# A change to a kernel

A Trainium2 kernel in raw Bass. Each change is traced through the code before it is run; then its result is given, and at the end why.

## The inputs

From the reference program:

~~~python
kernel_name = 'mk_adj_preln_d4_adj_r2_6fa247'
~~~

The reference program's inputs, by name, type and shape:

~~~text
x: float32 [128, 64, 256]
adj: bool [128, 64, 64]
L0_gnn_Wq: float32 [256, 256]
L0_gnn_bq: float32 [256]
L0_gnn_Wk: float32 [256, 256]
L0_gnn_bk: float32 [256]
L0_gnn_Wv: float32 [256, 256]
L0_gnn_bv: float32 [256]
L0_gnn_Wo: float32 [256, 256]
L0_gnn_bo: float32 [256]
L1_gnn_Wq: float32 [256, 256]
L1_gnn_Wk: float32 [256, 256]
L1_gnn_Wv: float32 [256, 256]
L1_gnn_Wo: float32 [256, 256]
L1_gnn_bo: float32 [256]
L2_gnn_W: float32 [4, 256, 256]
L2_gnn_bW: float32 [4, 256]
L2_gnn_attn: float32 [4, 256, 256]
L2_gnn_A_w: float32 [256, 1024]
L2_gnn_fc_w: float32 [256, 256]
L2_gnn_g1_w: float32 [256, 256]
L2_gnn_g2_w: float32 [256, 256]
L2_gnn_gbias: float32 [256]
L3_gnn_Wq: float32 [256, 256]
L3_gnn_Wk: float32 [256, 256]
L3_gnn_Wv: float32 [256, 256]
L3_gnn_Wo: float32 [256, 256]
L3_gnn_bo: float32 [256]
~~~

## The kernel

This version passes the check below. Parts that the changes do not touch are left out, as marked.

~~~python
from contextlib import ExitStack
import concourse.bass as bass
import numpy as np
from concourse import mybir
F32 = mybir.dt.float32
F32R = mybir.dt.float32r
BF16 = mybir.dt.bfloat16
U8 = mybir.dt.uint8
ALU = mybir.AluOpType
ACT = mybir.ActivationFunctionType
AX_X = mybir.AxisListType.X
P = 128
SQ = 64
D = 256
DC = D // P
NB = 4
TOK = NB * SQ
TT = TOK // P
H2 = 4
L2 = 3
LO = 32
RH = LO + H2
SLOTS = 2
EPS = 1e-5
MASKED = -1e30
ATT = [dict(layer=0, heads=8, mats=0, bias=1), dict(layer=1, heads=4, mats=4, bias=2),
       dict(layer=3, heads=4, mats=8, bias=3)]
M_G, M_W, M_A, M_FG, M_G2, MATS = 12, 16, 20, 24, 26, 27
R_WNAT, R_WT, R_ATT, R_AW, R_FCT, R_FCNAT, R_G1T, R_G2T, RAW = 12, 16, 20, 24, 28, 29, 30, 31, 32
C_ID, C_EYE, C_STATIC, C_ONES, C_SEL1, C_SEL2, C_SELAB, C_HALF, C_HEADS, C_RT, CST = 0, 128, 192, 384, 512, 640, 896, 898, 899, 768, 903
SPLITS = [(M_W, R_WT, 4), (0, 0, 4), (4, 4, 4), (8, 8, 4), (M_A, R_AW, 4), (M_FG, R_FCT, 1), (M_G2, R_G2T, 1)]
# ... lines 32 to 48 left out
    c[0:4, C_SEL1:C_SEL1 + P] = 0
    c[2:4, C_SEL1:C_SEL1 + P] = 1
    c[4:6, C_SEL2:C_SEL2 + P] = 1
    c[[0, 2, 4, 32], C_SELAB] = 1
    c[[1, 3, 5], C_SELAB + 1] = 1
    for part in (0, LO):
        rows = np.arange(part, part + H2)
        c[rows, C_HEADS + rows - part] = 1
        c[rows, C_RT:C_RT + P] = 1
    c[:, C_HALF] = -0.5
    return c
H_BANKS, O_BANKS, Y_BANKS = (0, 3), (2, 0), (2, 3)
E_BANKS, G_BANKS = (2, 3, 0, 1), (3, 1)
ORDER = {e: (66, (1,) * 111) for e in ("pe", "act", "dve", "pool")}
class Counts:
    def __init__(self, i, keep=lambda x: x):
        self.once = keep(i + 1)
        self.before = None if isinstance(i, int) and i == 0 else keep(i * 16)
        self.two = [keep(i * 2 + (n + 1)) for n in range(2)]
        self.four = [keep(i * 4 + (n + 1)) for n in range(4)]
        self.six = [keep(i * 6 + (n + 1)) for n in range(6)]
        self.eight = [keep(i * 8 + (n + 1)) for n in range(8)]
        self.att = [keep(i * 3 + (n + 1)) for n in range(3)]
        self.dma = keep(i * 16 + 16)
        self.dma2 = keep(i * 32 + 32)
def build(nc, x_in, adjq_in, adjt_in, mats_in, cols_in, rows_in, cst_in, out):
    GROUPS = x_in.shape[0] // TOK
    ITERS = GROUPS // SLOTS
# ... lines 77 to 81 left out
    with ctx:
        def sb(name, shape, dt, scope=ctx):
            return scope.enter_context(nc.sbuf_tensor(name, shape, dt))
        def sem(name):
            return ctx.enter_context(nc.semaphore(name))
        WHI = sb("w_hi", [P, MATS, DC, D], F32R)
        WLO = sb("w_lo", [P, MATS, DC, D], F32R)
        ROWS = sb("bias_rows", [SQ, H2 * D], F32R)
        SELR = sb("sel_rows", [P, 4, P], F32R)
        CF = sb("consts", [P, P + SQ + 1 + H2], F32)
        STATIC = sb("static_masks", [P, 3, SQ], BF16)
        COLS = sb("bias_cols", [P, 12], F32)
        CVEC = sb("c_vec", [P, DC, H2], F32)
        UVEC = sb("u_vec", [P, 2, DC, RH], F32R)
        S0 = sb("s0", [RH, 1], F32)
        IDENT = CF[:, 0:P]
        EYE = CF[:, P:P + SQ]
        HALF = CF[:, P + SQ:P + SQ + 1]
        HEADS = CF[0:RH, P + SQ + 1:P + SQ + 1 + H2]
        X, XN, HT, MASKA, MASKO, ADJ8, ADJT8, SMALL = ([] for _ in range(8))
# ... lines 102 to 110 left out
        STATS = [m[:, 0:12].rearrange("p (t c) -> p t c", t=TT) for m in SMALL]
        MV = [m[:, 12:16].rearrange("p (t c) -> p t c", t=TT) for m in SMALL]
        VE = [m[:, 16:18] for m in SMALL]
        RSTD = [m[:, 18:20] for m in SMALL]
        ROWMAX = [m[:, 20:36] for m in SMALL]
        ROWSUM = [m[:, 36:52] for m in SMALL]
        RECIP = [m[:, 52:68] for m in SMALL]
        scope = ExitStack()
        RAWM = sb("raw_mats", [P, RAW, DC, D], F32, scope)
        T1 = RAWM[:, R_WT:R_WT + H2, :, :]
        RAWR = sb("raw_rows", [SQ, H2 * D], F32, scope)
        RAWRH = HT[0][0:SQ, :, :, :].rearrange("p j c k -> p (j c k)")
        RAWC = sb("raw_consts", [P, CST], F32, scope)
        A1 = sb("attn_b", [P, DC, H2], F32, scope)
        S0M = sb("s0_matrix", [RH, H2], F32, scope)
        BPAD = sb("b_padded", [P, DC, RH], F32, scope)
        UPAD = sb("u_padded", [P, DC, RH], F32, scope)
# ... lines 128 to 142 left out
        WIDE, AT, F, RS, CT = ([] for _ in range(5))
# ... lines 144 to 150 left out
        PS = ctx.enter_context(nc.psum_tensor("ps", [P, 8, 512], F32))
        def bank(s, n):
            return PS[:, 4 * s + n, :]
        def o_view(s, c):
            return PS[:, 4 * s + O_BANKS[c]:4 * s + O_BANKS[c] + 2, 0:P].rearrange("p e (t q) -> p t e q", q=SQ)
        def e_view(s, part, oc, h):
            return WIDE[s][:, part, oc, :].rearrange("p (b h q) -> p b h q", h=H2, q=SQ)[:, :, h, :]
        def e_bank(s, b, oc):
            return bank(s, b)[:, oc * TOK:oc * TOK + TOK].rearrange("p (b q) -> p b q", q=SQ)
        def tanh_buf(s, t):
            return XN[s][:, :] if t == 0 else F[s][:, 0:512]
        ONCE = (["r_ps", "r_hi", "r_lo", "r4_ready", "hh_ready", "hl_ready",
                 "ha_sb", "x_ha", "hat_ps", "hat_hi", "hat_lo", "res2"])
        TWICE = ["diff", "gated", "s2_ps", "tanh", "at_f", "at_hi", "at_lo", "rs_ps", "rs_hi", "rs_lo", "g_ps", "gate_t", "masks"]
        FOUR = ["e_ps", "e_hi", "e_lo", "ah_ps", "ah_hi", "ah_lo", "hp_ps", "ct_hi", "ct_lo", "ha_mm"]
        NORM = ["bn", "var", "ve", "rstd", "xn_ready", "hT_ps", "hT_hi", "hT_lo"]
        ATTS = ["q_ps", "k_ps", "v_ps", "q_sb", "k_sb", "v_sb", "s_ps", "masked", "rowmax", "exp", "recip", "probs",
                 "pt_ps", "pt_sb", "o_ps", "oT_hi", "oT_lo", "y_ps", "res"]
        S = [{n: sem(f"{n}_{s}") for n in ONCE + TWICE + FOUR + NORM + ATTS + ["x_in", "adj_in", "adjT_in", "stored"]}
# ... lines 170 to 175 left out
        NORM_OF = (0, 1, 3, 2)
        def norm_count(a, v):
            return v.four[NORM_OF[a]]
        def units(a):
            first, blocks = ((0, 2), (4, 1), (6, 1))[a]
            return [(first + 2 * j + cj, 2 * j + cj, j, cj) for j in range(blocks) for cj in range(2)]
        def turned(a):
            us = units(a)
            return [us[0:2], us[2:4]] if len(us) == 4 else [us[0:1], us[1:2]]
        def norm_halves(a, v):
            return v.eight[2 * NORM_OF[a]:2 * NORM_OF[a] + 2]
        def att_steps(a):
            us = units(a)
            softmax = []
            for i in range(len(us) + 1):
                softmax += [("mask", a, u) for u in us[i:i + 1]] + [("max", a, u) for u in us[max(i - 1, 0):i]]
            return ([("bn", a, 0), ("bn", a, 1), ("stats", a, 0), ("norm", a, 0)] + [("masks", a, 0)] * (a == 0)
                    + [("turn", a, 0), ("turn", a, 1), ("q", a, 0), ("k", a, 0), ("v", a, 0)]
                    + [("scores", a, u) for u in us] + softmax + [("soft", a, u) for u in us]
                    + [("pt", a, 0), ("pt", a, 1), ("pv", a, 0), ("pv", a, 1), ("out", a, 0), ("out", a, 1)])
# ... lines 196 to 201 left out
        STEPS = att_steps(0) + att_steps(1) + L2_STEPS + att_steps(2)
# ... lines 203 to 206 left out
            def turn(first, now, before):
                done = 0
                for k in range(n):
                    step(0, STEPS[k], now)
                    for done in range(done + 1, done + merge[k] + 1):
                        if done > lag:
                            step(1, STEPS[done - lag - 1], now)
                        elif not first:
                            step(1, STEPS[n - lag + done - 1], before)
# ... lines 216 to 222 left out
        def alone(eng):
            eng.sem_inc(setup["waited"], 1)
        @block.sync
        def _(sp):
# ... lines 227 to 234 left out
            def load_x(s, g):
                sp.dma_start(X[s][:, :].rearrange("p (t d) -> p t d", t=TT), x_v[:, g, :, :]).then_inc(S[s]["x_in"], 16)
            def load_adj(s, g):
                for half in range(2):
                    sp.dma_start(ADJ8[s][SQ * half:SQ * half + SQ, :], adjq_v[:, g, :]).then_inc(S[s]["adj_in"], 16)
            def load_adjT(s, g):
                for e in range(2):
                    sp.dma_start(ADJT8[s][SQ * e:SQ * e + SQ, :, e, :], adjt_v[e, :, g, :, :]
                                 ).then_inc(S[s]["adjT_in"], 16)
# ... lines 244 to 247 left out
            def turn(s, g, gnext, now):
                if gnext is not None:
# ... lines 250 to 254 left out
                    load_adjT(s, gnext)
                sp.wait_ge(S[s]["res"], now.six[5])
                if gnext is not None:
                    alone(sp)
# ... lines 259 to 276 left out
            def step(s, what, v):
                k, a, i = what
                sm = S[s]
                if k == "stats":
                    n = norm_count(a, v)
                    pool.wait_ge(sm["ve"], n)
                    nc.gpsimd.tensor_tensor(RSTD[s], VE[s], HALF.broadcast_to([P, TT]), ALU.pow
                                            ).then_inc(sm["rstd"], 1)
                elif k == "r":
                    pool.wait_ge(sm["r_lo"], v.once)
                    nc.gpsimd.tensor_tensor(
                        R4[s][0:RH, :].rearrange("p (b h q) -> p b h q", h=H2, q=SQ),
                        RS[s][0:RH, 0:TOK].bitcast(F32).rearrange("p (b q) -> p b q", q=SQ).unsqueeze(2).broadcast_to([RH, NB, H2, SQ]),
                        HEADS.unsqueeze(1).unsqueeze(3).broadcast_to([RH, NB, H2, SQ]), ALU.mult
                        ).then_inc(sm["r4_ready"], 1)
                elif k == "hat" and i == 0:
                    pool.wait_ge(sm["ha_sb"], v.once)
                    nc.gpsimd.tensor_tensor(X[s][:, :], X[s][:, :], F[s][:, 0:512], ALU.add).then_inc(sm["x_ha"], 1)
# ... lines 295 to 297 left out
        def _(pe):
            def mm(o, lhsT, rhs, start, stop):
                return nc.tensor.matmul(o, lhsT, rhs, start=start, stop=stop, skip_group_check=True)
            def split3(o, terms, start=True, stop=True):
                n = 3 * len(terms)
                i = 0
                for lh, ll, rh, rl in terms:
                    for a, b in ((lh, rh), (lh, rl), (ll, rh)):
                        last = mm(o, a, b, start and i == 0, stop and i == n - 1)
                        i += 1
                return last
# ... lines 309 to 324 left out
            for h in range(H2):
                pe.wait_ge(setup["t1_sb"], h + 1)
                for ic in range(DC):
                    for c in range(DC):
                        last = mm(PS[:, h, ic * D:ic * D + D], RAWM[:, R_WNAT + h, c, ic * P:ic * P + P],
                                  T1[:, h, c, :], c == 0, c == DC - 1)
                last.then_inc(setup["g_ps"], 1)
            pe.wait_ge(raw_sems[5], 16)
            for ic in range(DC):
                for c in range(DC):
                    last = mm(PS[:, 5, ic * D:ic * D + D], RAWM[:, R_FCNAT, c, ic * P:ic * P + P],
                              RAWM[:, R_G1T, c, :], c == 0, c == DC - 1)
            last.then_inc(setup["g_ps"], 1)
            pe.wait_ge(setup["vec_sb"], 1)
            for h in range(H2):
# ... lines 340 to 353 left out
            pe.wait_ge(setup["vec_sb"], 3)
            pe.wait_ge(setup["rows"], 4)
            def transposed_h(s, a, c, v):
                for t in range(TT):
                    if c == 0:
                        pe.wait_ge(S[s]["xn_ready"], norm_halves(a, v)[t])
                    last = nc.tensor.transpose(bank(s, H_BANKS[c])[:, t * P:t * P + P],
                                               XN[s][:, t * D + c * P:t * D + c * P + P], IDENT)
                last.then_inc(S[s]["hT_ps"], 1)
            def features_out(s, o, m, oc, halves=None):
                for c in range(DC):
                    if halves:
                        pe.wait_ge(S[s]["hT_lo"], halves[c])
                    last = split3(o, [(WHI[:, m, c, oc * P:oc * P + P], WLO[:, m, c, oc * P:oc * P + P],
                                       HT[s][:, 0, c, :], HT[s][:, 1, c, :])], start=c == 0, stop=c == DC - 1)
                return last
            def tokens_out(o, actT, t, m, bias=None, start=True, ready=None, halves=()):
                for c in range(DC):
                    if ready is not None and t == 0:
                        pe.wait_ge(ready, halves[c])
                    last = split3(o, [(actT(0, c)[:, t * P:t * P + P], actT(1, c)[:, t * P:t * P + P],
                                       WHI[:, m, c, :], WLO[:, m, c, :])],
                                  start=start and c == 0, stop=bias is None and c == DC - 1)
                if bias is not None:
                    last = mm(o, SELR[0:SQ, 1, :], ROWS[:, bias * D:bias * D + D], False, True)
                return last
            def att(s, k, a, i, v):
                sm, L, n = S[s], ATT[a], v.att[a]
                hd = D // L["heads"]
                two = L["heads"] == 8
                if k == "turn":
                    transposed_h(s, a, i, v)
                elif k in ("q", "k"):
                    b = 1 if k == "q" else 2
                    for oc in range(DC):
# ... lines 389 to 413 left out
                elif k == "pt":
                    for u, _, j, cj in turned(a)[i]:
                        pe.wait_ge(sm["probs"], v.eight[u])
                        for at in range(cj * TOK, cj * TOK + TOK, P):
                            last = nc.tensor.transpose(bank(s, 1 - i)[:, at:at + P], PR[s][:, j, at:at + P], IDENT)
                    last.then_inc(sm["pt_ps"], 1)
                elif k == "pv":
                    if i == 0:
                        pe.wait_ge(sm["v_sb"], n)
                    pe.wait_ge(sm["pt_sb"], v.six[2 * a + (1 if two else i)])
                    alone(pe)
                    for h in range(i * L["heads"] // 2, (i + 1) * L["heads"] // 2):
                        r, half, blocks = h * hd % P, h % 2, 2 if two else 1
                        j, cj = h // 2 % blocks, h // 2 // blocks
                        for t in range(TT):
                            for e in range(2):
                                at = cj * 256 + t * P + half * SQ
                                last = mm(bank(s, O_BANKS[i] + e)[r:r + hd, t * SQ:t * SQ + SQ],
                                          V[s][SQ * e:SQ * e + SQ, t, h * hd:h * hd + hd],
                                          PTS[s][SQ * e:SQ * e + SQ, j, at:at + SQ], True, True)
                    last.then_inc(sm["o_ps"], 1)
                elif k == "out":
                    tokens_out(bank(s, Y_BANKS[i])[:, 0:D], lambda j, c: OT[s][:, j, c, :], i, L["mats"] + 3,
                               L["bias"], ready=sm["oT_lo"], halves=v.six[2 * a:]).then_inc(sm["y_ps"], 1)
            def l2(s, k, i, v):
                sm, n = S[s], v.once
                wide = lambda j, c: WIDE[s][:, j, c, :]
                ct = lambda h: (CT[s][:, 0, :], CT[s][:, 1, :]) if h % 2 == 0 else (AT[s][:, 0, 0, :], AT[s][:, 1, 0, :])
                if k == "turn":
                    transposed_h(s, L2, i, v)
                elif k == "r":
                    for c in range(DC):
                        pe.wait_ge(sm["hT_lo"], norm_halves(L2, v)[c])
                        last = split3(bank(s, 1)[0:RH, 0:TOK], [(UVEC[:, 0, c, :], UVEC[:, 1, c, :],
                                                                 HT[s][:, 0, c, :], HT[s][:, 1, c, :])],
                                      start=c == 0, stop=c == DC - 1)
                    last.then_inc(sm["r_ps"], 1)
                elif k == "e":
                    if i == H2 - 1:
                        pe.wait_ge(sm["r_lo"], n)
                    for oc in range(DC):
                        last = features_out(s, bank(s, E_BANKS[i])[:, oc * TOK:oc * TOK + TOK], M_G + i, oc)
                    last.then_inc(sm["e_ps"], 1)
                elif k == "s2":
                    o = bank(s, 2 + i)
                    for c in range(DC):
                        if i == 0:
                            pe.wait_ge(sm["e_lo"], v.eight[6 + c])
                        split3(o, [(HT[s][:, 0, c, i * P:i * P + P], HT[s][:, 1, c, i * P:i * P + P],
                                    wide(0, c)[:, i * 512:i * 512 + 512], wide(1, c)[:, i * 512:i * 512 + 512])],
                               start=c == 0, stop=False)
                    if i == 0:
                        pe.wait_ge(sm["r4_ready"], n)
                    mm(o, SELR[0:RH, 3, :], R4[s][0:RH, i * 512:i * 512 + 512], False, True
                       ).then_inc(sm["s2_ps"], 1)
                elif k == "a":
                    pe.wait_ge(sm["at_lo"], v.two[i])
                    for j in range(2):
                        last = mm(bank(s, i), SELR[:, 0, :], AT[s][:, j, i, :], j == 0, j == 1)
                    last.then_inc(sm["rs_ps"], 1)
                elif k == "ah":
                    for c in range(DC):
                        if i:
                            pe.wait_ge(sm["rs_lo"], v.two[c])
                        at = i * D + c * P
                        split3(bank(s, 2 * (1 - i) + c), [(CT[s][:, 0, at:at + P], CT[s][:, 1, at:at + P],
                                                           AT[s][:, 0, i, :], AT[s][:, 1, i, :])]
                               ).then_inc(sm["ah_ps"], 1)
                elif k == "hp":
                    part = lambda x: x.rearrange("p (b h q) -> p b h q", h=H2, q=SQ)[:, :, i, :]
                    for oc in range(DC):
                        o = bank(s, i % 2)[:, oc * TOK:oc * TOK + TOK]
                        for c in range(DC):
                            if i == 0 and oc == 0:
                                pe.wait_ge(sm["ah_lo"], v.four[2 + c])
                            split3(o, [(WHI[:, M_W + i, c, oc * P:oc * P + P], WLO[:, M_W + i, c, oc * P:oc * P + P],
                                        part(wide(0, c)), part(wide(1, c)))], start=c == 0, stop=False)
                        last = mm(o, ROWS[:, i * D + oc * P:i * D + oc * P + P], part(RS[s][:, :]), False, True)
                    last.then_inc(sm["hp_ps"], 1)
                elif k == "ha":
                    pe.wait_ge(sm["ct_lo"], v.four[i])
                    hi, lo = ct(i)
                    for t in range(TT):
                        for c in range(DC):
                            at = c * TOK + t * P
                            m = M_A + i
                            for j, (x, w) in enumerate(((hi, WHI), (hi, WLO), (lo, WHI))):
                                last = mm(bank(s, 2)[:, t * D:t * D + D], x[:, at:at + P], w[:, m, c, :],
                                          i == 0 and t == 0 and c == 0 and j == 0,
                                          i == H2 - 1 and t == TT - 1 and c == DC - 1 and j == 2)
                    last.then_inc(sm["ha_mm"], 1)
                elif k == "hf":
                    o = bank(s, G_BANKS[i])
                    split3(o, [(HT[s][:, 0, c, i * P:i * P + P], HT[s][:, 1, c, i * P:i * P + P],
                                WHI[:, M_FG:M_FG + 2, c, :], WLO[:, M_FG:M_FG + 2, c, :]) for c in range(DC)],
                           stop=False)
                    mm(o[:, D:2 * D], SELR[0:SQ, 2, :], ROWS[:, 0:D], False, False)
                elif k == "hat":
                    if i == 0:
                        pe.wait_ge(sm["ha_sb"], n)
                    for t in range(TT):
                        last = nc.tensor.transpose(bank(s, 2 * i)[:, t * P:t * P + P],
                                                   F[s][:, t * D + i * P:t * D + i * P + P], IDENT)
                    last.then_inc(sm["hat_ps"], 1)
                elif k == "g":
                    tokens_out(bank(s, G_BANKS[i])[:, D:2 * D], lambda j, c: CT[s][:, j, c * TOK:c * TOK + TOK], i,
                               M_G2, start=False, ready=sm["hat_lo"], halves=v.two).then_inc(sm["g_ps"], 1)
            def step(s, what, v):
                k, a, i = what
                if a == L2:
                    l2(s, k, i, v)
                else:
                    att(s, k, a, i, v)
            passes(pe, step, ORDER["pe"])
        @block.scalar
        def _(act):
            fn = nc.scalar.activation
            act.wait_ge(cst_ready, 48)
            fn(CF[:, 0:P + SQ], RAWC[:, C_ID:C_ID + P + SQ], ACT.Copy)
            fn(CF[:, P + SQ:P + SQ + 1 + H2], RAWC[:, C_HALF:C_HALF + 1 + H2], ACT.Copy).then_inc(setup["consts"], 1)
            fn(STATIC[:, :, :], RAWC[:, C_STATIC:C_STATIC + 3 * SQ], ACT.Copy)
            fn(SELR[:, :, :], RAWC[:, C_ONES:C_ONES + 4 * P], ACT.Copy).then_inc(setup["consts"], 1)
            fn(RAWRH[:, :], RAWR[:, :], ACT.Copy).then_inc(setup["rows"], 1)
            def split_hi(first, last):
                for m, r, k in SPLITS[first:last]:
                    act.wait_ge(raw_sems[max(r // 4 - 2, 0)], 48 if r < R_WNAT else 16)
                    fn(WHI[:, m:m + k, :, :], RAWM[:, r:r + k, :, :], ACT.Copy).then_inc(setup["w_hi"], 1)
            split_hi(0, 1)
            act.wait_ge(setup["w_lo"], 1)
            for h in range(H2):
                act.wait_ge(setup["t1_ps"], h + 1)
                fn(T1[:, h, :, :], PS[:, h, :], ACT.Copy).then_inc(setup["t1_sb"], 1)
            split_hi(1, 4)
            for n in range(H2 + 1):
                act.wait_ge(setup["g_ps"], n + 1)
                m, b = (M_G + n, n) if n < H2 else (M_FG + 1, 5)
                fn(WHI[:, m, :, :], PS[:, b, :], ACT.Copy).then_inc(setup["g_hi"], 1)
            split_hi(4, len(SPLITS))
            def h_hi(s, c, halves):
                act.wait_ge(S[s]["hT_ps"], halves[c])
                fn(HT[s][:, 0, c, :], bank(s, H_BANKS[c])[:, 0:TOK], ACT.Relu).then_inc(S[s]["hT_hi"], 1)
            def att(s, k, a, i, v):
                sm, n = S[s], v.att[a]
# ... lines 557 to 567 left out
                elif k == "v":
                    act.wait_ge(sm["v_ps"], n)
                    fn(V[s][:, :, :], bank(s, 3), ACT.Copy).then_inc(sm["v_sb"], 1)
                elif k == "max":
                    u, m, j, cj = i
                    act.wait_ge(sm["rowmax"], v.eight[u])
                    for b in range(NB):
                        at, row = (cj * NB + b) * SQ, m * NB + b
# ... lines 576 to 578 left out
                elif k == "pt":
                    act.wait_ge(sm["pt_ps"], v.six[2 * a + i])
                    us = turned(a)[i]
                    _, _, j, cj = us[0]
                    at = slice(cj * TOK, (cj + len(us)) * TOK)
                    fn(PTS[s][:, j, at], bank(s, 1 - i)[:, at], ACT.Copy).then_inc(sm["pt_sb"], 1)
                elif k == "pv":
                    act.wait_ge(sm["o_ps"], v.six[2 * a + i])
                    fn(OT[s][:, 0, i, :].rearrange("p (t e q) -> p t e q", t=TT, e=2), o_view(s, i), ACT.Copy
                       ).then_inc(sm["oT_hi"], 1)
            def l2(s, k, i, v):
                sm, n = S[s], v.once
                if k == "turn":
                    h_hi(s, i, norm_halves(L2, v))
                elif k == "h":
                    fn(CT[s][:, 0, :], XN[s][:, :], ACT.Relu).then_inc(sm["hh_ready"], 1)
                elif k == "r":
                    act.wait_ge(sm["r_ps"], n)
                    fn(RS[s][0:RH, 0:TOK], bank(s, 1)[0:RH, 0:TOK], ACT.Identity, bias=S0[:, :]
                       ).then_inc(sm["r_hi"], 1)
                elif k == "e":
                    act.wait_ge(sm["e_ps"], v.four[i])
                    for oc in range(DC):
                        last = fn(e_view(s, 0, oc, i), e_bank(s, E_BANKS[i], oc), ACT.Identity,
                                  bias=CVEC[:, oc, i:i + 1])
                    last.then_inc(sm["e_hi"], 1)
                elif k == "s2":
                    if i == 0:
                        act.wait_ge(sm["hl_ready"], n)
                    act.wait_ge(sm["s2_ps"], v.two[i])
                    fn(tanh_buf(s, i), bank(s, 2 + i), ACT.Tanh).then_inc(sm["tanh"], 1)
                elif k == "a":
                    act.wait_ge(sm["at_f"], v.two[i])
                    fn(AT[s][:, 0, i, :], tanh_buf(s, i), ACT.Copy).then_inc(sm["at_hi"], 1)
                    act.wait_ge(sm["rs_ps"], v.two[i])
                    fn(RS[s][:, i * 512:i * 512 + 512], bank(s, i)[0:SQ, :], ACT.Copy).then_inc(sm["rs_hi"], 1)
                elif k == "ah":
                    for c in range(DC):
                        act.wait_ge(sm["ah_ps"], v.four[2 * i + c])
                        fn(WIDE[s][:, 0, c, i * 512:i * 512 + 512], bank(s, 2 * (1 - i) + c), ACT.Copy
                           ).then_inc(sm["ah_hi"], 1)
                elif k == "hp":
                    act.wait_ge(sm["hp_ps"], v.four[i])
                    if i >= 2:
                        act.wait_ge(sm["ha_mm"], v.four[i - 2])
                    fn(CT[s][:, 0, :] if i % 2 == 0 else AT[s][:, 0, 0, :], bank(s, i % 2), ACT.Relu
                       ).then_inc(sm["ct_hi"], 1)
                elif k == "ha" and i == H2 - 1:
                    act.wait_ge(sm["ha_mm"], v.four[i])
                    fn(F[s][:, 0:512], bank(s, 2), ACT.Copy).then_inc(sm["ha_sb"], 1)
                elif k == "hat":
                    act.wait_ge(sm["hat_ps"], v.two[i])
                    at = slice(i * TOK, i * TOK + TOK)
                    fn(CT[s][:, 0, at], bank(s, 2 * i)[:, 0:TOK], ACT.Copy).then_inc(sm["hat_hi"], 1)
                elif k == "g":
                    act.wait_ge(sm["g_ps"], v.two[i])
                    fn(XN[s][:, i * D:i * D + D], bank(s, G_BANKS[i])[:, D:2 * D], ACT.Tanh, scale=0.5
                       ).then_inc(sm["gate_t"], 1)
            def step(s, what, v):
                k, a, i = what
                if a == L2:
                    l2(s, k, i, v)
                else:
                    att(s, k, a, i, v)
            passes(act, step, ORDER["act"])
        @block.vector
        def _(dve):
            tt, ts, stt = nc.vector.tensor_tensor, nc.vector.tensor_scalar, nc.vector.scalar_tensor_tensor
            def lo_part(o, full, hi):
                return tt(o, full, hi.bitcast(F32), ALU.subtract)
            dve.wait_ge(setup["rows"], 1)
            tt(RAWR[:, :], RAWR[:, :], RAWRH[:, :].bitcast(F32), ALU.subtract).then_inc(setup["rows"], 1)
            dve.wait_ge(setup["rows"], 2)
            ts(RAWR[:, :], RAWR[:, :], RAWC[0:SQ, C_SELAB + 1:C_SELAB + 2], None, ALU.mult).then_inc(setup["rows"], 1)
            dve.wait_ge(setup["rows"], 3)
            stt(ROWS[:, :], RAWRH[:, :].bitcast(F32), RAWC[0:SQ, C_SELAB:C_SELAB + 1], RAWR[:, :], ALU.mult, ALU.add
                ).then_inc(setup["rows"], 1)
            def split_lo(first, last):
                for n in range(first, last):
                    m, r, k = SPLITS[n]
                    dve.wait_ge(setup["w_hi"], n + 1)
                    lo_part(WLO[:, m:m + k, :, :], RAWM[:, r:r + k, :, :], WHI[:, m:m + k, :, :]
                            ).then_inc(setup["w_lo"], 1)
# ... lines 662 to 681 left out
            dve.wait_ge(setup["u"], 2)
            nc.vector.tensor_copy(UVEC[:, 0, :, :], UPAD[:, :, :]).then_inc(setup["u"], 1)
            dve.wait_ge(setup["u"], 3)
            lo_part(UVEC[:, 1, :, :], UPAD[:, :, :], UVEC[:, 0, :, :])
            tt(S0M[:, :], PS[0:RH, 4, 0:H2], HEADS, ALU.mult).then_inc(setup["vec_sb"], 1)
            dve.wait_ge(setup["vec_sb"], 2)
            nc.vector.reduce_sum(S0[:, :], S0M[:, :], AX_X).then_inc(setup["vec_sb"], 1)
            dve.wait_ge(setup["vec_sb"], 3)
            def x_ready(s, a, t, v):
                sm = S[s]
                if a == L2:
                    dve.wait_ge(sm["res"], v.six[2 + t])
                elif a == 0:
                    dve.wait_ge(sm["x_in"], v.dma)
                elif a == 1:
                    dve.wait_ge(sm["res"], v.six[t])
                else:
                    dve.wait_ge(sm["res2"], v.once)
            def bn(s, a, t, v):
                x_ready(s, a, t, v)
                nc.vector.bn_stats(STATS[s][:, t, :], X[s][:, t * D:t * D + D]).then_inc(S[s]["bn"], 1)
            def stats(s, a, v):
                sm, n = S[s], norm_count(a, v)
                dve.wait_ge(sm["bn"], norm_halves(a, v)[1])
                alone(dve)
                for t in range(TT):
                    last = nc.vector.bn_aggr(MV[s][:, t, :], STATS[s][:, t, :])
                last.then_inc(sm["var"], 1)
                dve.wait_ge(sm["var"], n)
                ts(VE[s], MV[s][:, :, 1], EPS, None, ALU.add).then_inc(sm["ve"], 1)
            def norm(s, a, v, before):
                if a == 0 and before is not None:
                    dve.wait_ge(S[s]["stored"], before)
                dve.wait_ge(S[s]["rstd"], norm_count(a, v))
                for t in range(TT):
                    ts(XN[s][:, t * D:t * D + D], X[s][:, t * D:t * D + D], MV[s][:, t, 0:1],
                       RSTD[s][:, t:t + 1], ALU.subtract, ALU.mult).then_inc(S[s]["xn_ready"], 1)
            def masks(s, v):
                sm = S[s]
                dve.wait_ge(sm["adj_in"], v.dma2)
                ts(MASKA[s][:, :], ADJ8[s][:, :], -1.0, -MASKED, ALU.add, ALU.mult).then_inc(sm["masks"], 1)
                dve.wait_ge(sm["masks"], v.two[0])
                tt(MASKO[s][:, :].rearrange("p (b k) -> p b k", b=NB), MASKA[s][:, :].rearrange("p (b k) -> p b k", b=NB),
                   EYE.unsqueeze(1).broadcast_to([P, NB, SQ]), ALU.max).then_inc(sm["masks"], 1)
            def h_lo(s, c, halves):
                dve.wait_ge(S[s]["hT_hi"], halves[c])
                stt(HT[s][:, 1, c, :], bank(s, H_BANKS[c])[:, 0:TOK], 0.0,
                    HT[s][:, 0, c, :].bitcast(F32), ALU.max, ALU.subtract).then_inc(S[s]["hT_lo"], 1)
            def att(s, k, a, i, v):
                sm, L, n = S[s], ATT[a], v.att[a]
# ... lines 732 to 754 left out
                elif k == "mask":
                    u, m, j, cj = i
                    at = slice(cj * TOK, cj * TOK + TOK)
                    dve.wait_ge(sm["s_ps"], v.eight[u])
                    if two and m == 3:
                        dve.wait_ge(sm["masks"], v.two[1])
                        mask = rows(MASKO[s][:, :])
                    elif two:
# ... lines 763 to 767 left out
                elif k == "max":
                    u, m, j, cj = i
                    dve.wait_ge(sm["masked"], v.eight[u])
                    nc.vector.reduce_max(ROWMAX[s][:, m * NB:m * NB + NB], rows(PR[s][:, j, cj * TOK:cj * TOK + TOK]),
                                         AX_X, negate=True).then_inc(sm["rowmax"], 1)
                elif k == "soft":
                    u, m, j, cj = i
                    p = rows(PR[s][:, j, cj * TOK:cj * TOK + TOK])
                    recip = RECIP[s][:, m * NB:m * NB + NB]
                    dve.wait_ge(sm["exp"], v.eight[u])
                    nc.vector.reciprocal(recip, ROWSUM[s][:, m * NB:m * NB + NB]).then_inc(sm["recip"], 1)
                    dve.wait_ge(sm["recip"], v.eight[u])
                    tt(p, p, recip.unsqueeze(2).broadcast_to([P, NB, SQ]), ALU.mult).then_inc(sm["probs"], 1)
                elif k == "pv":
                    dve.wait_ge(sm["oT_hi"], v.six[2 * a + i])
                    order = lambda x: x.rearrange("p (t e q) -> p t e q", t=TT, e=2)
                    lo_part(order(OT[s][:, 1, i, :]), o_view(s, i), order(OT[s][:, 0, i, :])).then_inc(sm["oT_lo"], 1)
                elif k == "out":
                    at = slice(i * D, i * D + D)
                    dve.wait_ge(sm["y_ps"], v.six[2 * a + i])
                    tt((XN if a == 2 else X)[s][:, at], bank(s, Y_BANKS[i])[:, 0:D], X[s][:, at], ALU.add
                       ).then_inc(sm["res"], 1)
            def l2(s, k, i, v):
                sm, n = S[s], v.once
                if k == "bn":
                    bn(s, L2, i, v)
                elif k == "stats":
                    stats(s, L2, v)
                elif k == "norm":
                    norm(s, L2, v, None)
                elif k == "turn":
                    h_lo(s, i, norm_halves(L2, v))
                elif k == "h":
                    dve.wait_ge(sm["hh_ready"], n)
                    stt(CT[s][:, 1, :], XN[s][:, :], 0.0, CT[s][:, 0, :].bitcast(F32), ALU.max, ALU.subtract
                        ).then_inc(sm["hl_ready"], 1)
                elif k == "r":
                    dve.wait_ge(sm["r_hi"], n)
                    stt(RS[s][LO:RH, 0:TOK], bank(s, 1)[LO:RH, 0:TOK], S0[LO:RH, :],
                        RS[s][LO:RH, 0:TOK].bitcast(F32), ALU.add, ALU.subtract).then_inc(sm["r_lo"], 1)
                elif k == "e":
                    dve.wait_ge(sm["e_hi"], v.four[i])
                    for oc in range(DC):
                        stt(e_view(s, 1, oc, i), e_bank(s, E_BANKS[i], oc), CVEC[:, oc, i:i + 1],
                            e_view(s, 0, oc, i).bitcast(F32), ALU.add, ALU.subtract).then_inc(sm["e_lo"], 1)
                elif k == "s2":
                    if i == 0:
                        dve.wait_ge(sm["adjT_in"], v.dma2)
                    dve.wait_ge(sm["tanh"], v.two[i])
                    seen = ADJT8[s][:, i, :, :].unsqueeze(2).broadcast_to([P, 2, H2, SQ])
                    view = tanh_buf(s, i).rearrange("p (e h q) -> p e h q", e=2, h=H2)
                    tt(view, view, seen, ALU.mult).then_inc(sm["at_f"], 1)
                elif k == "a":
                    dve.wait_ge(sm["at_hi"], v.two[i])
                    lo_part(AT[s][:, 1, i, :], tanh_buf(s, i), AT[s][:, 0, i, :]).then_inc(sm["at_lo"], 1)
                    dve.wait_ge(sm["rs_hi"], v.two[i])
                    at = slice(i * 512, i * 512 + 512)
                    lo_part(RS[s][32:SQ, at], bank(s, i)[32:SQ, :], RS[s][32:SQ, at]).then_inc(sm["rs_lo"], 1)
                elif k == "ah":
                    at = slice(i * 512, i * 512 + 512)
                    for c in range(DC):
                        dve.wait_ge(sm["ah_hi"], v.four[2 * i + c])
                        lo_part(WIDE[s][:, 1, c, at], bank(s, 2 * (1 - i) + c), WIDE[s][:, 0, c, at]
                                ).then_inc(sm["ah_lo"], 1)
                elif k == "hp":
                    dve.wait_ge(sm["ct_hi"], v.four[i])
                    hi, lo = ((CT[s][:, 0, :], CT[s][:, 1, :]) if i % 2 == 0 else (AT[s][:, 0, 0, :], AT[s][:, 1, 0, :]))
                    stt(lo, bank(s, i % 2), 0.0, hi.bitcast(F32), ALU.max, ALU.subtract).then_inc(sm["ct_lo"], 1)
                elif k == "hat":
                    dve.wait_ge(sm["hat_hi"], v.two[i])
                    at = slice(i * TOK, i * TOK + TOK)
                    lo_part(CT[s][:, 1, at], bank(s, 2 * i)[:, 0:TOK], CT[s][:, 0, at]).then_inc(sm["hat_lo"], 1)
                elif k == "g":
                    dve.wait_ge(sm["gate_t"], v.two[i])
                    diff = F[s][:, 512 + i * D:512 + i * D + D]
                    tt(diff, bank(s, G_BANKS[i])[:, 0:D], F[s][:, i * D:i * D + D], ALU.subtract).then_inc(sm["diff"], 1)
                    dve.wait_ge(sm["diff"], v.two[i])
                    stt(diff, XN[s][:, i * D:i * D + D], 1.0, diff, ALU.add, ALU.mult).then_inc(sm["gated"], 1)
                elif k == "sum":
                    dve.wait_ge(sm["x_ha"], n)
                    dve.wait_ge(sm["gated"], v.two[1])
                    stt(X[s][:, :], F[s][:, 512:1024], 0.5, X[s][:, :], ALU.mult, ALU.add).then_inc(sm["res2"], 1)
            def step(s, what, v):
                k, a, i = what
                if a == L2:
                    l2(s, k, i, v)
                else:
                    att(s, k, a, i, v)
            passes(dve, step, ORDER["dve"])
def kernel(**inputs):
# ... lines 858 to 862 left out
    W = a["L2_gnn_W"]
# ... lines 864 to 868 left out
    cols = np.concatenate([chunks(a["L0_gnn_bq"]), chunks(a["L0_gnn_bk"]), chunks(a["L2_gnn_bW"])], axis=1)
# ... lines 870 to 881 left out
    args = [nc.dram_tensor(k, v.shape, mybir.dt.from_np(v.dtype), kind="ExternalInput").ap() for k, v in arrays.items()]
    out = nc.dram_tensor("out", (boards * SQ, D), F32, kind="ExternalOutput").ap()
# ... lines 884 to 887 left out
~~~

## The check

Each version is built for the chip and then run in the instruction-level simulator with its race detector on. The run must end, and the outputs must be finite and agree with the reference within bounds. A version can fail by a data race, a semaphore race, a deadlock, NaN or inf, wrong values, a read of memory that it has not written, or a refusal by the build. The simulator fills memory that was never written with NaN and refuses most reads of bytes that still belong to an earlier tile.

## Change 1, to the kernel above

~~~diff
--- before.py
+++ after.py
@@ -58,7 +58,7 @@
     c[:, C_HALF] = -0.5
     return c
 H_BANKS, O_BANKS, Y_BANKS = (0, 3), (2, 0), (2, 3)
-E_BANKS, G_BANKS = (2, 3, 0, 1), (3, 1)
+E_BANKS, HEAD_BANKS, G_BANKS, HAT_BANKS = (2, 3, 0, 1), (3, 1), (0, 1), (3, 2)
 ORDER = {e: (66, (1,) * 111) for e in ("pe", "act", "dve", "pool")}
 class Counts:
     def __init__(self, i, keep=lambda x: x):
@@ -363,17 +363,25 @@
             def features_out(s, o, m, oc, halves=None):
                 for c in range(DC):
                     if halves:
+                        pe.wait_ge(S[s]["hT_hi"], halves[c])
+                    mm(o, WHI[:, m, c, oc * P:oc * P + P], HT[s][:, 0, c, :], c == 0, False)
+                    mm(o, WLO[:, m, c, oc * P:oc * P + P], HT[s][:, 0, c, :], False, False)
+                for c in range(DC):
+                    if halves:
                         pe.wait_ge(S[s]["hT_lo"], halves[c])
-                    last = split3(o, [(WHI[:, m, c, oc * P:oc * P + P], WLO[:, m, c, oc * P:oc * P + P],
-                                       HT[s][:, 0, c, :], HT[s][:, 1, c, :])], start=c == 0, stop=c == DC - 1)
+                    last = mm(o, WHI[:, m, c, oc * P:oc * P + P], HT[s][:, 1, c, :], False, c == DC - 1)
                 return last
-            def tokens_out(o, actT, t, m, bias=None, start=True, ready=None, halves=()):
+            def tokens_out(o, actT, t, m, bias=None, start=True, ready=(), halves=()):
+                at = slice(t * P, t * P + P)
                 for c in range(DC):
-                    if ready is not None and t == 0:
-                        pe.wait_ge(ready, halves[c])
-                    last = split3(o, [(actT(0, c)[:, t * P:t * P + P], actT(1, c)[:, t * P:t * P + P],
-                                       WHI[:, m, c, :], WLO[:, m, c, :])],
-                                  start=start and c == 0, stop=bias is None and c == DC - 1)
+                    if ready and t == 0:
+                        pe.wait_ge(ready[0], halves[c])
+                    mm(o, actT(0, c)[:, at], WHI[:, m, c, :], start and c == 0, False)
+                    mm(o, actT(0, c)[:, at], WLO[:, m, c, :], False, False)
+                for c in range(DC):
+                    if ready and t == 0:
+                        pe.wait_ge(ready[1], halves[c])
+                    last = mm(o, actT(1, c)[:, at], WHI[:, m, c, :], False, bias is None and c == DC - 1)
                 if bias is not None:
                     last = mm(o, SELR[0:SQ, 1, :], ROWS[:, bias * D:bias * D + D], False, True)
                 return last
@@ -433,8 +441,10 @@
                                           PTS[s][SQ * e:SQ * e + SQ, j, at:at + SQ], True, True)
                     last.then_inc(sm["o_ps"], 1)
                 elif k == "out":
+                    if i == 0:
+                        pe.wait_ge(sm["oT_lo"], v.six[2 * a])
                     tokens_out(bank(s, Y_BANKS[i])[:, 0:D], lambda j, c: OT[s][:, j, c, :], i, L["mats"] + 3,
-                               L["bias"], ready=sm["oT_lo"], halves=v.six[2 * a:]).then_inc(sm["y_ps"], 1)
+                               L["bias"], ready=(sm["oT_hi"], sm["oT_lo"]), halves=v.six[2 * a:]).then_inc(sm["y_ps"], 1)
             def l2(s, k, i, v):
                 sm, n = S[s], v.once
                 wide = lambda j, c: WIDE[s][:, j, c, :]
@@ -442,11 +452,14 @@
                 if k == "turn":
                     transposed_h(s, L2, i, v)
                 elif k == "r":
+                    o = bank(s, 1)[0:RH, 0:TOK]
+                    for c in range(DC):
+                        pe.wait_ge(sm["hT_hi"], norm_halves(L2, v)[c])
+                        mm(o, UVEC[:, 0, c, :], HT[s][:, 0, c, :], c == 0, False)
+                        mm(o, UVEC[:, 1, c, :], HT[s][:, 0, c, :], False, False)
                     for c in range(DC):
                         pe.wait_ge(sm["hT_lo"], norm_halves(L2, v)[c])
-                        last = split3(bank(s, 1)[0:RH, 0:TOK], [(UVEC[:, 0, c, :], UVEC[:, 1, c, :],
-                                                                 HT[s][:, 0, c, :], HT[s][:, 1, c, :])],
-                                      start=c == 0, stop=c == DC - 1)
+                        last = mm(o, UVEC[:, 0, c, :], HT[s][:, 1, c, :], False, c == DC - 1)
                     last.then_inc(sm["r_ps"], 1)
                 elif k == "e":
                     if i == H2 - 1:
@@ -456,19 +469,25 @@
                     last.then_inc(sm["e_ps"], 1)
                 elif k == "s2":
                     o = bank(s, 2 + i)
+                    keys = lambda j, c: HT[s][:, j, c, i * P:i * P + P]
+                    cols = slice(i * 512, i * 512 + 512)
+                    if i == 0:
+                        pe.wait_ge(sm["e_lo"], v.eight[1])
+                        pe.wait_ge(sm["e_hi"], v.four[3])
+                    for c in range(DC):
+                        mm(o, keys(0, c), wide(0, c)[:, cols], c == 0, False)
+                        mm(o, keys(1, c), wide(0, c)[:, cols], False, False)
                     for c in range(DC):
                         if i == 0:
                             pe.wait_ge(sm["e_lo"], v.eight[6 + c])
-                        split3(o, [(HT[s][:, 0, c, i * P:i * P + P], HT[s][:, 1, c, i * P:i * P + P],
-                                    wide(0, c)[:, i * 512:i * 512 + 512], wide(1, c)[:, i * 512:i * 512 + 512])],
-                               start=c == 0, stop=False)
+                        mm(o, keys(0, c), wide(1, c)[:, cols], False, False)
                     if i == 0:
                         pe.wait_ge(sm["r4_ready"], n)
                     mm(o, SELR[0:RH, 3, :], R4[s][0:RH, i * 512:i * 512 + 512], False, True
                        ).then_inc(sm["s2_ps"], 1)
                 elif k == "a":
-                    pe.wait_ge(sm["at_lo"], v.two[i])
-                    for j in range(2):
+                    for j, part in enumerate(("at_hi", "at_lo")):
+                        pe.wait_ge(sm[part], v.two[i])
                         last = mm(bank(s, i), SELR[:, 0, :], AT[s][:, j, i, :], j == 0, j == 1)
                     last.then_inc(sm["rs_ps"], 1)
                 elif k == "ah":
@@ -481,26 +500,33 @@
                                ).then_inc(sm["ah_ps"], 1)
                 elif k == "hp":
                     part = lambda x: x.rearrange("p (b h q) -> p b h q", h=H2, q=SQ)[:, :, i, :]
+                    if i == 0:
+                        pe.wait_ge(sm["ah_lo"], v.four[1])
                     for oc in range(DC):
-                        o = bank(s, i % 2)[:, oc * TOK:oc * TOK + TOK]
+                        o = bank(s, HEAD_BANKS[i % 2])[:, oc * TOK:oc * TOK + TOK]
+                        for c in range(DC):
+                            if i == 0 and oc == 0:
+                                pe.wait_ge(sm["ah_hi"], v.four[2 + c])
+                            mm(o, WHI[:, M_W + i, c, oc * P:oc * P + P], part(wide(0, c)), c == 0, False)
+                            mm(o, WLO[:, M_W + i, c, oc * P:oc * P + P], part(wide(0, c)), False, False)
+                        mm(o, ROWS[:, i * D + oc * P:i * D + oc * P + P], part(RS[s][:, :]), False, False)
                         for c in range(DC):
                             if i == 0 and oc == 0:
                                 pe.wait_ge(sm["ah_lo"], v.four[2 + c])
-                            split3(o, [(WHI[:, M_W + i, c, oc * P:oc * P + P], WLO[:, M_W + i, c, oc * P:oc * P + P],
-                                        part(wide(0, c)), part(wide(1, c)))], start=c == 0, stop=False)
-                        last = mm(o, ROWS[:, i * D + oc * P:i * D + oc * P + P], part(RS[s][:, :]), False, True)
+                            last = mm(o, WHI[:, M_W + i, c, oc * P:oc * P + P], part(wide(1, c)), False, c == DC - 1)
                     last.then_inc(sm["hp_ps"], 1)
                 elif k == "ha":
+                    hi, lo = ct(i)
+                    tiles = [(t, c, c * TOK + t * P) for t in range(TT) for c in range(DC)]
+                    pe.wait_ge(sm["ct_hi"], v.four[i])
+                    for t, c, at in tiles:
+                        mm(bank(s, 2)[:, t * D:t * D + D], hi[:, at:at + P], WHI[:, M_A + i, c, :],
+                           i == 0 and t == 0 and c == 0, False)
+                        mm(bank(s, 2)[:, t * D:t * D + D], hi[:, at:at + P], WLO[:, M_A + i, c, :], False, False)
                     pe.wait_ge(sm["ct_lo"], v.four[i])
-                    hi, lo = ct(i)
-                    for t in range(TT):
-                        for c in range(DC):
-                            at = c * TOK + t * P
-                            m = M_A + i
-                            for j, (x, w) in enumerate(((hi, WHI), (hi, WLO), (lo, WHI))):
-                                last = mm(bank(s, 2)[:, t * D:t * D + D], x[:, at:at + P], w[:, m, c, :],
-                                          i == 0 and t == 0 and c == 0 and j == 0,
-                                          i == H2 - 1 and t == TT - 1 and c == DC - 1 and j == 2)
+                    for t, c, at in tiles:
+                        last = mm(bank(s, 2)[:, t * D:t * D + D], lo[:, at:at + P], WHI[:, M_A + i, c, :],
+                                  False, i == H2 - 1 and t == TT - 1 and c == DC - 1)
                     last.then_inc(sm["ha_mm"], 1)
                 elif k == "hf":
                     o = bank(s, G_BANKS[i])
@@ -512,12 +538,12 @@
                     if i == 0:
                         pe.wait_ge(sm["ha_sb"], n)
                     for t in range(TT):
-                        last = nc.tensor.transpose(bank(s, 2 * i)[:, t * P:t * P + P],
+                        last = nc.tensor.transpose(bank(s, HAT_BANKS[i])[:, t * P:t * P + P],
                                                    F[s][:, t * D + i * P:t * D + i * P + P], IDENT)
                     last.then_inc(sm["hat_ps"], 1)
                 elif k == "g":
                     tokens_out(bank(s, G_BANKS[i])[:, D:2 * D], lambda j, c: CT[s][:, j, c * TOK:c * TOK + TOK], i,
-                               M_G2, start=False, ready=sm["hat_lo"], halves=v.two).then_inc(sm["g_ps"], 1)
+                               M_G2, start=False, ready=(sm["hat_hi"], sm["hat_lo"]), halves=v.two).then_inc(sm["g_ps"], 1)
             def step(s, what, v):
                 k, a, i = what
                 if a == L2:
@@ -621,7 +647,7 @@
                     act.wait_ge(sm["hp_ps"], v.four[i])
                     if i >= 2:
                         act.wait_ge(sm["ha_mm"], v.four[i - 2])
-                    fn(CT[s][:, 0, :] if i % 2 == 0 else AT[s][:, 0, 0, :], bank(s, i % 2), ACT.Relu
+                    fn(CT[s][:, 0, :] if i % 2 == 0 else AT[s][:, 0, 0, :], bank(s, HEAD_BANKS[i % 2]), ACT.Relu
                        ).then_inc(sm["ct_hi"], 1)
                 elif k == "ha" and i == H2 - 1:
                     act.wait_ge(sm["ha_mm"], v.four[i])
@@ -629,7 +655,7 @@
                 elif k == "hat":
                     act.wait_ge(sm["hat_ps"], v.two[i])
                     at = slice(i * TOK, i * TOK + TOK)
-                    fn(CT[s][:, 0, at], bank(s, 2 * i)[:, 0:TOK], ACT.Copy).then_inc(sm["hat_hi"], 1)
+                    fn(CT[s][:, 0, at], bank(s, HAT_BANKS[i])[:, 0:TOK], ACT.Copy).then_inc(sm["hat_hi"], 1)
                 elif k == "g":
                     act.wait_ge(sm["g_ps"], v.two[i])
                     fn(XN[s][:, i * D:i * D + D], bank(s, G_BANKS[i])[:, D:2 * D], ACT.Tanh, scale=0.5
@@ -832,11 +858,11 @@
                 elif k == "hp":
                     dve.wait_ge(sm["ct_hi"], v.four[i])
                     hi, lo = ((CT[s][:, 0, :], CT[s][:, 1, :]) if i % 2 == 0 else (AT[s][:, 0, 0, :], AT[s][:, 1, 0, :]))
-                    stt(lo, bank(s, i % 2), 0.0, hi.bitcast(F32), ALU.max, ALU.subtract).then_inc(sm["ct_lo"], 1)
+                    stt(lo, bank(s, HEAD_BANKS[i % 2]), 0.0, hi.bitcast(F32), ALU.max, ALU.subtract).then_inc(sm["ct_lo"], 1)
                 elif k == "hat":
                     dve.wait_ge(sm["hat_hi"], v.two[i])
                     at = slice(i * TOK, i * TOK + TOK)
-                    lo_part(CT[s][:, 1, at], bank(s, 2 * i)[:, 0:TOK], CT[s][:, 0, at]).then_inc(sm["hat_lo"], 1)
+                    lo_part(CT[s][:, 1, at], bank(s, HAT_BANKS[i])[:, 0:TOK], CT[s][:, 0, at]).then_inc(sm["hat_lo"], 1)
                 elif k == "g":
                     dve.wait_ge(sm["gate_t"], v.two[i])
                     diff = F[s][:, 512 + i * D:512 + i * D + D]
~~~

### Trace

1. Hunks in order.
 - Constants: `HEAD_BANKS` = (3,1) is new, `G_BANKS` goes from (3,1) to (0,1), `HAT_BANKS` = (3,2) is new.
 - `features_out`: hi products behind `hT_hi`, lo products behind `hT_lo`.
 - `tokens_out`: same split, `ready` is now a pair of semaphores.
 - `out`: an extra `oT_lo` wait, pair (`oT_hi`,`oT_lo`).
 - `r`: the split in bank 1.
 - `s2`: waits `e_lo` eight[1], `e_hi` four[3], then `e_lo` eight[6+c].
 - `a`: `at_hi`, then `at_lo`.
 - `hp` (PE): banks 3,1, waits `ah_lo` four[1], `ah_hi`, `ah_lo`, bias row moved before the lo products.
 - `ha`: `ct_hi`, hi products, `ct_lo`, lo products, bank 2.
 - `hat`, `g`: new banks and pair waits.
 - ACT and DVE: readers of `hp` and `hat` take the new bank names.

2. Readers and writers of the renamed banks. PE `hp`, ACT `hp` and DVE `hp` all use `HEAD_BANKS[i % 2]`. PE, ACT and DVE `hat` all use `HAT_BANKS[i]`. `hf`, `g`, the ACT tanh and the DVE `diff` all use `G_BANKS[i]`. No printed reader is left on an old number.

3. `features_out`. Suspicion: does the weaker first wait uncover bytes or a bank?
 - With halves, PE waits `hT_hi` for c=0, issues WHI·hi with start True and WLO·hi with start False, repeats for c=1, then waits `hT_lo` twice. HT[:,0] is ACT's output, counted by `hT_hi`; HT[:,1] is DVE's, counted by `hT_lo`. All three products per c are present.
 - `q` writes bank 1 (`b = 1`), while DVE `h_lo` still reads banks 0 and 3. No shared bank.
 - Earlier users of bank 1 are done: `hT_hi` follows `hT_ps`, which follows `xn_ready`, which follows the previous layer's residual. PE itself waited for both `oT_lo` counts in the previous `out`; after L2, `res2` waits `gated`.
 - `v` lands in bank 3, an H bank, but `q` has by then waited `hT_lo` to its end. The call site's halves argument is in left-out lines, as before.

4. `tokens_out` and `out`. The PSUM hazard is that `out` 0 writes bank 2, while `o_view(s,0)` covers banks 2 and 3 and DVE reads it after `oT_hi`.
 - With only `oT_hi`, PE would collide with DVE. The new line `pe.wait_ge(sm["oT_lo"], v.six[2 * a])` stands before the first product. For a=1 that is count 3 in the first round, which is pv 0 of that layer (two increments per layer).
 - DVE's second read, `o_view(s,1)`, is in banks 0 and 1, untouched by `out`.
 - `out` 1 has t=1 and takes no waits, but `out` 0 passed `oT_hi` and `oT_lo` for c=0 and 1. Bank 3 was freed by the same first count.
 - The tuple is nonempty, so `if ready` is true as intended. The bias matmul still ends the group.

5. `r`. Output rows 0:36 of bank 1, start only at c=0, five more products without start. Its last wait is `hT_lo` for c=1, so later `e` 1 (bank 3) and `e` 2 (bank 0) find the H banks read. `e` passes no halves and therefore relies on `r`, which still waits everything.

6. `s2`. Bank 2 held `e` 0, bank 3 held `e` 1.
 - DVE increments `e_lo` once per oc, so `e` 0 gives 2 and eight[1] is 2 in round 0: bank 2 is read before the start matmul. DVE itself waits `e_hi`, so ACT's read is covered too.
 - `e_hi` four[3] = 4 means all four heads of both oc have hi parts, as the increment is on the last oc. The hi products read all heads: right.
 - Lo of c=0 needs `e` 3, oc 0, the seventh increment, eight[6] = 7; c=1 needs 8. Both match.
 - For i=1, bank 3 needs `e_lo` 4; PE has passed 8. Start is at c=0 only.

7. `a`. PE writes bank i after `at_hi`. Banks 0 and 1 held `e` 2 and `e` 3, whose reads are covered by `e_lo` 8 in `s2` 0. AT[:,0,i] is ACT's, AT[:,1,i] DVE's; each is read after its own count. DVE's lo needs only `at_hi`, so no cycle. At its end PE has still seen `at_lo`, so `ah` finds what it had before.

8. `hp`. Bank 3 held `ah` 0, c=1 (2·1+1 = 3).
 - That bank is read by ACT, then by DVE as the second `ah_lo` increment. The new wait `ah_lo` four[1] = 2 closes it before the first matmul.
 - Hi operands span both 512-halves. `ah_hi` four[2] = 3 covers i=1, c=0, and four[3] = 4 covers c=1; the i=0 halves came earlier.
 - The bias row reads RS, all 64 rows; `ah` 1 had waited `rs_lo` for both halves.
 - Lo waits are `ah_lo` 3, then 4. After oc 0 of head 0 everything is ready.
 - `hp` 1 writes bank 1, held by `ah` 1, c=1, freed by `ah_lo` 4, already passed.
 - Each oc has its own start; the second clears bits of the bank after oc 0 has finished adding, so no sum is lost.
 - `hp` 2 back in bank 3 needs `ct_lo` of head 0, which `ha` 0 waits for. The order of `L2_STEPS` is left out; the same spacing served bank 0 before.

9. `ha`. Suspicion: reordering within the open group of bank 2.
 - Head 0: the start matmul clears the bank's bits, t=0 accumulates, t=1 finds clear bits and overwrites, then adds. Heads 1 to 3 have no start. The stop is the last lo product of head 3.
 - hi is read after `ct_hi`, lo after `ct_lo`. Reuse of CT by head 2 waits `ha_mm` four[0], which comes after the lo products; DVE's lo write follows `ct_hi`. Bank 2 was last read as `ah` 0, c=0, `ah_lo` 1.

10. `hf`, `hat`, `g` in the new banks.
 - `hf` 0 starts a group in bank 0 that `g` 0 later adds to without start. Nothing in between may start in bank 0: heads use 3 and 1, `ha` 2, `hat` 3 and 2. Clean.
 - Bank 0's last reader is `ah` 1, c=0, `ah_lo` 3, waited by `hp` 0. That closes it if `hf` 0 follows `hp` 0; the step list is left out. `hf` 1 keeps bank 1.
 - `hat` 0 in bank 3 follows `hp` 2, whose `ct_lo` was waited by `ha` 2; it also waits `ha_sb`. `hat` 1 in bank 2 follows ACT's copy counted by `ha_sb`.
 - `g` 0 may now write bank 0 while DVE reads bank 3 or 2 for the lo part: different banks. `g` 1 writes bank 1. The DVE `diff` read of bank 0 overlaps only `g` 1 in bank 1.
 - Next `turn` writes banks 0 and 3 after `xn_ready`, which needs `res2`, hence `gated` and the earlier `hat_lo`.

11. Waits and deadlock. Every PE wait added is implied by one that PE already made in the same step, and each counter has one incrementing engine. PE is never made later than before at the end of a step, so no new cycle appears. No new SBUF, no new dtype, and both operands stay F32R.

12. Weighing. No fault was found. The riskiest new access is the write of `out` 0 into bank 2 beside DVE's lo pass; `pe.wait_ge(sm["oT_lo"], v.six[2 * a])` closes it. The residual doubt is the hidden place of `hf` 0 relative to `hp` 0, now that it uses bank 0; a fault there would be a data race. The forecast is a pass.

Verdict before the run: it passes the check (chance of passing: 88 in 100).

### Result

The version passed the check.

## Why change 1 passed

A near version failed with a data race:

~~~text
PsumBankConflict: PSUM bank conflict (core 0): PE WRITE(ps) and the earlier DVE READ(ps) both use PSUM bank 2, partitions 0-31, and nothing orders them: the earlier instruction is DVE instruction #92 and engine PE is only synchronized with DVE instructions through #90.
[cut]
~~~

From that version to this one:

~~~diff
--- before.py
+++ after.py
@@ -473,4 +473,5 @@
                     cols = slice(i * 512, i * 512 + 512)
                     if i == 0:
+                        pe.wait_ge(sm["e_lo"], v.eight[1])
                         pe.wait_ge(sm["e_hi"], v.four[3])
                     for c in range(DC):
~~~

The easiest break is `s2` 0. Its opening matmul, `mm(o, keys(0, c), wide(0, c)[:, cols], c == 0, False)`, writes bank 2, where `e` 0 left its sums (`E_BANKS` starts with 2). DVE reads that bank twice for the lo parts, once per oc. The old code first waited `e_lo` eight[6], which is 7 in the first round and implied those reads. Moving the hi products ahead of that wait removes this cover; `e_hi` four[3] orders only ACT's copies.

`pe.wait_ge(sm["e_lo"], v.eight[1])` restores it: count 2 is both oc of head 0. Bank 3, written by `s2` 1, is safe because PE has by then passed 8.

The near version lacks exactly that line. Its message names a PE write and DVE read #92 on bank 2, partitions 0-31, with PE synchronized only through #90. #92 is likely one of the `e` 0 lo reads, and #90 likely the `r_lo` producer that PE waits for at `e` 3; the message names neither.

The rule comes from the message and the PSUM skill page: two engines on one bank and quadrant must be ordered, whatever the bytes.

On a chip. No chip run of this version is shown, and a pass in the simulator leaves that open.

The trace in hindsight. The forecast was right. Step 6 decided it: it tied count 2 to both reads of `e` 0 before the start matmul, and the near version's run bears this out. 

Step 12 ranked `out` 0 as riskiest; its guard has the same form, but a version without it is not run. Steps 3, 8 and 10 leaned on left-out lines: the halves argument at the `q` call and the order of `L2_STEPS`. The pass settles the open doubt about `hf` 0 in bank 0 for the simulator's check only.

To carry over. When hi products are moved ahead of a wait on lo parts, check whether that wait also freed the output PSUM bank from another engine's reads, and that an earlier wait, such as one for an earlier count of the same semaphore, still covers them.
